# A change to a kernel

A Trainium2 kernel in raw Bass. Each change is traced through the code before it is run; then its result is given, and at the end why.

## The inputs

From the reference program:

~~~python
kernel_name = 'mk_xattn_ffn_d2_seqx_r8_c9b1b0'
~~~

The reference program's inputs, by name, type and shape:

~~~text
x: float32 [4, 512, 128]
ctx_768: float32 [4, 77, 96]
L0_xattn_Wq: float32 [128, 128]
L0_xattn_bq: float32 [128]
L0_xattn_Wk: float32 [96, 128]
L0_xattn_bk: float32 [128]
L0_xattn_Wv: float32 [96, 128]
L0_xattn_bv: float32 [128]
L0_xattn_Wo: float32 [128, 128]
L0_xattn_bo: float32 [128]
L0_ffn_Ws1: float32 [128, 64]
L0_ffn_Ws2: float32 [64, 128]
L0_ffn_W1: float32 [8, 128, 64]
L0_ffn_W2: float32 [8, 64, 128]
L0_ffn_Wr: float32 [128, 8]
L1_xattn_Wq: float32 [128, 128]
L1_xattn_bq: float32 [128]
L1_xattn_Wk: float32 [96, 128]
L1_xattn_bk: float32 [128]
L1_xattn_Wv: float32 [96, 128]
L1_xattn_bv: float32 [128]
L1_ffn_Ws: float32 [128, 8]
L1_ffn_bs: float32 [8]
L1_ffn_W1: float32 [8, 128, 512]
L1_ffn_b1: float32 [8, 512]
L1_ffn_W2: float32 [8, 512, 128]
L1_ffn_b2: float32 [8, 128]
~~~

## The kernel

This version passes the check below. Parts that the changes do not touch are left out, as marked.

~~~python
from contextlib import ExitStack
import numpy as np
import concourse.bass as bass
from concourse import mybir
F32 = mybir.dt.float32
BF16 = mybir.dt.bfloat16
F16 = mybir.dt.float16
I32 = mybir.dt.int32
U16 = mybir.dt.uint16
ALU = mybir.AluOpType
ACT = mybir.ActivationFunctionType
X = mybir.AxisListType.X
P = 128
B, T, D = 4, 512, 128
J = T // P
NT = B * J
NK, DC = 77, 96
H = 16
HD = D // H
HK = H * NK
G = 4
GH = H // G
GK = GH * NK
GC = -(-GK // P)
CW = -(-GK // GC)
CH = G * GC
WINDOW = max(c * CW % NK for c in range(GC)) + CW
GD = GH * HD
E, F = 8, 512
FC = F // P
CAP = B * T // E
SH = CAP // P
F0 = 64
EPS = 1e-5
CLAMP = 1e4
PART_MAX = 256.0
ROW = D + E
BITS = 30
HEAD_GROUPS = ((0, 6), (6, 6), (12, 4))
FAST, SLOTS = 2, CH
GROUPS = ((0, 0, 1), (0, 1, 2)) + tuple((e, 0, SH) for e in range(1, E))
NG = len(GROUPS)
WARM = 10
INDEX_GROUPS = ((0, 1), (1, 4), (4, 8))
RK = P // E
LEVELS = 6
ACT_T = B // 2
def chunk_rows(c):
    return min(CW, GK - c * CW)
def index_group(e):
    return [g for g, (e0, e1) in enumerate(INDEX_GROUPS) if e0 <= e < e1][0]
def constants():
    r = np.arange(P)
    ident = np.eye(P, dtype=np.float32)
    head_mask = (r[:, None] // HD == np.arange(H)[None]).astype(np.float32)
    part_mask = (r[:, None] % GD // HD == np.arange(GH)[None]).astype(np.float32)
    rows = np.arange(GC)[None, :, None] * CW + r[:, None, None]
    own_head = (rows // NK == np.arange(GD)[None, None] // HD) & (r[:, None, None] < CW) & (rows < GK)
    value_mask = own_head.astype(np.float32).reshape(P, GC * GD)
    slot = np.stack([r + P * s for s in range(SH)], 1).astype(np.float32)
# ... lines 61 to 63 left out
    before = (same & (r[:, None] % NT < r[None] % NT)).astype(np.float32)
# ... lines 65 to 76 left out
    level = (r[:, None] % RK + 1).astype(np.float32)
    return {"c_f32": np.concatenate([c32, own, part_mask, level], 1).copy(), "c_bf16": c16, "c_neg": neg16, "c_rows": crow,
            "c_bits": np.ascontiguousarray(cbits)}
def program(nc, a, out):
    NSTEP = BITS // FAST
    K = 1 << FAST
    with ExitStack() as ctx:
        def sb(name, shape, dt=F32):
            return ctx.enter_context(nc.sbuf_tensor(name, shape, dt))
        def sem(name):
            return ctx.enter_context(nc.semaphore(name))
        gather_rows = nc.dram_tensor("gather_rows", (B * T, ROW), F32).ap()
        psum = ctx.enter_context(nc.psum_tensor("psum", [P, 8, 512], F32))
        bank = [psum[:, i, :] for i in range(8)]
        NV = GC * GD
# ... lines 92 to 99 left out
        c16 = sb("c16", [P, 5 * P + CAP], BF16)
        neg_head = sb("neg_head", [P, HK], BF16)
        ident16, prefix, before, ones16, same16 = (c16[:, i * P:(i + 1) * P] for i in range(5))
        slots16 = c16[:, 5 * P:5 * P + CAP]
        tile_rows = sb("tile_rows", [P, E], F16)
# ... lines 105 to 114 left out
        w2 = sb("w2", [P, E, FC, D])
        b1_rows = sb("b1_rows", [E * FC, P])
        b1 = sb("b1", [P, E * FC])
        b2_rows = sb("b2_rows", [P, E, D])
        x = sb("x", [P, NT, D])
        res = sb("res", [P, NT, D])
        ctx_in = sb("ctx_in", [NK, B, DC])
        ctxT = sb("ctxT", [DC + 1, B, WINDOW])
        kT = sb("kT", [P, B, NK])
        k1T = sb("k1T", [P, B, NK])
        v1 = sb("v1", [NK, B, D])
        w_k4 = sb("w_k4", [DC + 1, G, 4, GD])
        w_q4 = sb("w_q4", [P, G, 4, GD])
        b_q4 = sb("b_q4", [P, G])
        k_parts = sb("k_parts", [P, G, B, NK], F16)
        k_stack = sb("k_stack", [P, B, G, GH, NK], F16)
        q_hi = sb("q_hi", [P, 2, T], F16)
        q_lo = sb("q_lo", [P, 2, T], F16)
        q_stack = sb("q_stack", [P, B, G, T], F16)
        v8 = sb("v8", [P, B, GC, G, GD])
        mrow = sb("mrow", [P, 2, J, H], BF16)
        mT = sb("mT", [P, 2, T], BF16)
        pT = sb("pT", [P, 2, CH, T])
        stats = sb("stats", [P, 4, J, 6])
        mv = sb("mv", [P, 5, J, 2])
        ve = sb("ve", [P, 5, J])
        rstd = sb("rstd", [P, 5, J])
        gain1 = sb("gain1", [P, NT])
        half_neg = sb("half_neg", [P, J])
        one_neg = sb("one_neg", [P, J])
        xn = sb("xn", [P, J, D])
        centre = sb("centre", [P, P])
        bq_rows = sb("bq_rows", [P, P])
        w_c = sb("w_c", [P, F0 + 2 * E])
        wq1_T = sb("wq1_T", [P, P])
        key_map = sb("key_map", [P, B, NK])
        key_bias = sb("key_bias", [P, B, NK])
        xnT = sb("xnT", [P, 4, T])
        rden = sb("rden", [P, T])
        reach = sb("reach", [P, B])
        attT = sb("attT", [P, T])
# ... lines 156 to 186 left out
        onehot = sb("onehot", [P, CAP], BF16)
        cumx = sb("cumx", [P, E, P], BF16)
        le = sb("le", [P, SH, E // 2, P], BF16)
        own_base = sb("own_base", [P, E])
        pcount = sb("pcount", [P, SH, E])
        idx = sb("idx", [P, SH, E], I32)
        xin = pT[:, 0, 0:5, :].rearrange("p a t -> p (a t)")[:, 0:E * SH * ROW].rearrange("p (e s n) -> p e s n", e=E, s=SH)
        xinT = sb("xinT", [P, 2, CAP])
        suspect = sb("suspect", [P, 6])
        scratch = xnT[:, 0, 0:E * NT]
        suspect16 = sb("suspect16", [P, 1], BF16)
        flag = sb("flag", [1, 1], I32)
        hg = pT[:, 1, 0:4, :].rearrange("p a t -> p (a t)").rearrange("p (u c n) -> p u c n", u=2, c=FC)
        y = pT[:, 1, 4:8, :].rearrange("p a t -> p (a t)").rearrange("p (e s n) -> p e s n", e=E, s=SH)
        S_ps, ST_ps = bank[0:2], bank[2:4]
        flag_ps = bank[7][0:1, 511:512]
        tail2_ps, tail1_ps, prep_ps = bank[4], bank[5:7], bank[7]
        def logits(ps):
            return ps[:, 0:J * E].rearrange("p (j e) -> p j e", j=J)
        v_ps = prep_ps[0:CW, 0:GC * D]
        mT_ps = prep_ps[0:H, 0:256].bitcast(BF16)
        O_ps, den_ps = tail1_ps
        spread_ps = [bank[0], bank[1], bank[6], bank[4]]
        level_ps = bank[6][:, 0:1]
        rank_ps = [(bank[0][:, 0:P], bank[0][:, P:2 * P]), (bank[1][:, 0:3 * P], bank[2][:, 0:3 * P]), (bank[3], bank[7])]
        row_ps = bank[4][:, 0:SH * E].rearrange("p (h e) -> p h e", h=SH)
        k4_ps, q4_ps = psum[:, 0:G, 0:B * NK], psum[:, G:2 * G, :]
        ld_x = [sem(f"ld_x{b}") for b in range(B)]
        ld_ctx, ld_c32, ld_c16, ld_kv, ld_q, ld_bo = (sem(n) for n in ("ld_ctx", "ld_c32", "ld_c16", "ld_kv", "ld_q", "ld_bo"))
        ld_neg, ld_k, ld_q0, ld_bq = sem("ld_neg"), sem("ld_k"), sem("ld_q0"), sem("ld_bq")
        ld_ffn, ld_rt, ld_rc, ld_b1, ld_b2 = (sem(n) for n in ("ld_ffn", "ld_rt", "ld_rc", "ld_b1", "ld_b2"))
        ld_w = [sem(f"ld_w{e}") for e in range(E)]
        out_base, out_add = sem("out_base"), sem("out_add")
        rows_out = [sem(f"rows_out{b}") for b in range(B)]
        got_first, got = sem("got_first"), [sem(f"got{e}") for e in range(E)]
        consts_set, ctxT_ps_done, ctxT_done = sem("consts_set"), sem("ctxT_ps_done"), sem("ctxT_done")
        w_4_done = sem("w_4_done")
        k4_ps_done, k_hi_done, k_lo_done, k_stack_done = (sem(n) for n in ("k4_ps_done", "k_hi_done", "k_lo_done", "k_stack_done"))
        q4_ps_done, q4_hi_done, q4_lo_done, b_q4_done = (sem(n) for n in ("q4_ps_done", "q4_hi_done", "q4_lo_done", "b_q4_done"))
        q_hi_done, q_lo_done = sem("q_hi_done"), sem("q_lo_done")
        q_stack_done = [sem(f"q_stack_done{b}") for b in range(B)]
# ... lines 228 to 234 left out
        q_ps_done = sem("q_ps_done")
        s_ps_done, max_done, mT_ps_done, mT_done = sem("s_ps_done"), sem("max_done"), sem("mT_ps_done"), sem("mT_done")
        st_ps_done, exp_done = sem("st_ps_done"), sem("exp_done")
        o_ps_done, attT_done = sem("o_ps_done"), sem("attT_done")
        wo_ps_done, res1_done, res0_done = sem("wo_ps_done"), sem("res1_done"), sem("res0_done")
# ... lines 240 to 256 left out
        UNITS = B + 1
        halves = ((0, J // 2, (bank[2], bank[3]), bank[5]), (J // 2, J, (bank[0], bank[1]), bank[7]))
        def units(t):
            return [(t, 0, J, tail1_ps, tail2_ps)] if t < B - 1 else [(t + k, *half) for k, half in enumerate(halves)]
        def moments(n, t):
            return n if n < 3 else 3 + t % 2
        def last_unit(t):
            return t + len(units(t))
        def tokens(dram, b):
            return dram[b].rearrange("(p j) d -> p j d", j=J)
        PREFIX = (("fetch", 4), ("rstd0", 2), ("norm0", 1), ("turn0", 1), ("turned0", 1), ("query", 1), ("queried", 1), ("score", 3))
        NAN = PREFIX + (("nan", 6),)
        TILE = PREFIX + (
            ("clip", 6), ("exp", 1), ("weigh", 4), ("weights_T", CH), ("weights_copy", GC), ("attend", CH), ("attended", 4),
            ("att_T", 1), ("att_copy", 1), ("project", 1), ("add_att", 3), ("rstd1", 2), ("norm1", 1), ("turn1", 1), ("turned1", 1),
            ("route", 1), ("top", 3), ("route_exp", 1), ("route_weights", 4))
# ... lines 273 to 279 left out
        LOADS = 32
        NAN_N, TILE_N = sum(n for _, n in NAN), sum(n for _, n in TILE)
        AFTER_NAN = LOADS + NT * NAN_N
        FLAGGED = 5
        TURNS_ALL = AFTER_NAN + FLAGGED + NT * TILE_N
        class Turns:
            def __init__(self, eng, stages, name, at):
                self.eng, self.at, self.k = eng, at + sum(n for _, n in stages[:[m for m, _ in stages].index(name)]), 0
            def __call__(self, held=True):
                self.eng.wait_ge(turn, self.at + self.k)
                if not held and self.eng is nc.vector:
                    self.eng.memset(idle[:, 0:1], 0.0)
                if not held and self.eng is nc.gpsimd:
                    self.eng.tensor_tensor(idle[:, 1:2], half_neg[:, 0:1], half_neg[:, 0:1], ALU.add)
                self.k += 1
            def end(self, ins):
                ins.then_inc(turn, 1)
        arena0, arena1 = (pT[:, u].rearrange("p c t -> p (c t)") for u in range(2))
        spans = {}
        at = 0
        for name, n in (("w", HK + CW), ("kbd", HK), ("wT", CH * P), ("x", D), ("n", D), ("nT", D), ("q", D), ("att", D), ("h", D),
                        ("v8", GC * D), ("v1", D), ("k1", NK + 1), ("row", ROW), ("stats", 6), ("mv", 2), ("ve", 1),
                        ("rstd", 1), ("m", H), ("den", H), ("lg", E), ("top", E), ("sel", E), ("a", E), ("b", E), ("one", 4)):
# ... lines 303 to 352 left out
        def layer_stats(eng, go):
            go(); go.end(eng.bn_stats(spans["stats"], spans["x"]))
            go(held=False); go.end(eng.bn_aggr(spans["mv"], spans["stats"]))
        def layer_rstd(eng, go):
            go(held=False); go.end(eng.tensor_scalar(spans["ve"], spans["mv"][:, 1:2], EPS, None, ALU.add))
            go(); go.end(eng.tensor_tensor(spans["rstd"], spans["ve"], half_neg[:, 0:1], ALU.pow))
        def normalised(eng, go, to):
            go(); go.end(eng.tensor_scalar(to, spans["x"], spans["mv"][:, 0:1], spans["rstd"], ALU.subtract, ALU.mult))
        def find_nan(eng, i):
            at = LOADS + i * NAN_N
            prefix_stages(eng, NAN, at, i)
            if eng is nc.vector:
                go = Turns(eng, NAN, "nan", at)
                w = spans["w"][:, 0:HK]
                for g, (h0, n) in enumerate(HEAD_GROUPS):
                    go(); go.end(eng.tensor_copy(w[:, h0 * NK:(h0 + n) * NK], bank[2 + g][:, 0:n * NK]))
                go(); go.end(eng.tensor_tensor(w, w, w, ALU.is_equal))
                go(); go.end(eng.tensor_reduce(spans["one"][:, 0:1], w, X, ALU.min))
                go(); go.end(eng.tensor_tensor(finite, finite, spans["one"][:, 0:1], ALU.min))
# ... lines 372 to 384 left out
        def run_tile(eng, i):
            at = AFTER_NAN + FLAGGED + i * TILE_N
            prefix_stages(eng, TILE, at, i)
            def stage(name):
                return Turns(eng, TILE, name, at)
            if eng is nc.vector:
                heads = spans["w"][:, 0:HK].rearrange("p (h k) -> p h k", h=H)
                go = stage("clip")
                go(); go.end(eng.tensor_copy(spans["v8"][0:CW], v8[0:CW, bass.ds(i // J, 1)].rearrange("p o c g d -> p (o c g d)")))
                for g, (h0, n) in enumerate(HEAD_GROUPS):
                    go(); go.end(eng.tensor_scalar(spans["w"][:, h0 * NK:(h0 + n) * NK], bank[2 + g][:, 0:n * NK], -CLAMP, CLAMP, ALU.max, ALU.min))
# ... lines 396 to 412 left out
                go(); go.end(eng.tensor_copy(spans["lg"], bank[1][:, 0:E]))
                go(held=False); go.end(eng.max(spans["top"], spans["lg"]))
                go(); go.end(eng.tensor_tensor(spans["a"][:, 0:1], spans["top"][:, 1:2], spans["top"][:, 0:1], ALU.subtract))
                go = stage("route_weights")
# ... lines 417 to 457 left out
            if eng is nc.tensor:
                go = stage("weights_T")
                for c in range(GC):
                    for g in range(G):
                        o = g * GK + c * CW
                        go(); go.end(eng.transpose(bank[5 + c][0:CW, g * P:(g + 1) * P], spans["w"][:, o:o + CW], ident))
                go = stage("attend")
                wT = spans["wT"].rearrange("p (c g t) -> p c g t", c=GC, g=G)
                for g in range(G):
                    for c in range(GC):
                        n, o = chunk_rows(c), c * D + g * GD
                        go(); go.end(eng.matmul(bank[0][:, g * GD:(g + 1) * GD], wT[0:n, c, g, :], spans["v8"][0:n, o:o + GD],
                                                start=(c == 0), stop=(c == GC - 1)))
                def turned(name, b, src, rows=P):
                    go = stage(name)
                    go(); go.end(eng.transpose(bank[b][0:rows, 0:P], src, ident))
                def product(name, to, lhsT, rhs):
                    go = stage(name)
                    go(); go.end(eng.matmul(to, lhsT, rhs, start=True, stop=True))
# ... lines 477 to 490 left out
            if eng is nc.scalar:
                def one(name, to, src, func=ACT.Copy, **more):
                    go = stage(name)
                    go(); go.end(eng.activation(to, src, func, **more))
# ... lines 495 to 497 left out
                for c in range(GC):
                    go(); go.end(eng.copy(wT[0:CW, c, :], bank[5 + c][0:CW, :]))
                one("att_copy", spans["nT"], bank[1][:, 0:P])
                one("turned1", spans["nT"], bank[0][:, 0:P])
# ... lines 502 to 505 left out
                one("queried1", spans["q"], bank[1][:, 0:P], ACT.Identity, bias=b_q[:, 1:2])
                one("exp1", spans["w"][:, 0:NK], spans["w"][:, 0:NK], ACT.Exp)
                one("weights1_copy", spans["wT"][0:NK, 0:P], bank[1][0:NK, 0:P])
                one("turned3", spans["nT"], bank[0][:, 0:P])
                one("exp2", spans["lg"], spans["lg"], ACT.Exp)
            if eng is nc.sync:
                go = stage("store")
                go()
                eng.dma_start(out.rearrange("b (p j) d -> p b j d", j=J)[:, bass.ds(i // J, 1), bass.ds(i % J, 1), :],
                              spans["x"].rearrange("p (a b d) -> p a b d", a=1, b=1)).then_inc(turn, 16)
                eng.dma_start(gather_rows.rearrange("(b p j) n -> p b j n", b=B, j=J)[:, bass.ds(i // J, 1), bass.ds(i % J, 1), :],
                              spans["row"].rearrange("p (a b d) -> p a b d", a=1, b=1)).then_inc(turn, 16)
        block = ctx.enter_context(nc.Block())
        @block.sync
        def _(sp):
            sp.dma_start(x[:, 0:J, :], tokens(a["x"], 0)).then_inc(ld_x[0], 16)
            sp.dma_start(w_q[:, 0, :], a["L0_xattn_Wq"]).then_inc(ld_q0, 16)
            sp.dma_start(x[:, J:2 * J, :], tokens(a["x"], 1)).then_inc(ld_x[1], 16)
            sp.dma_start(c16[:].bitcast(U16), a["c_bf16"]).then_inc(ld_c16, 16)
            sp.wait_ge(consts_set, 2)
            sp.dma_start(neg_head[0:H, :].bitcast(U16), a["c_neg"]).then_inc(ld_neg, 16)
            for b in range(2, B):
                sp.dma_start(x[:, b * J:(b + 1) * J, :], tokens(a["x"], b)).then_inc(ld_x[b], 16)
            for n, w in ((1, "L1_xattn_Wq"), (2, "L0_xattn_Wo")):
                sp.dma_start(w_q[:, n, :], a[w]).then_inc(ld_q, 16)
            sp.dma_start(b_q[:, 1:2], a["L1_xattn_bq"].rearrange("(d o) -> d o", o=1)).then_inc(ld_q, 16)
            sp.dma_start(bo_rows[:], a["L0_xattn_bo"].rearrange("(o d) -> o d", o=1).broadcast_to([P, D])).then_inc(ld_bo, 16)
            sp.dma_start(w_s1[:], a["L0_ffn_Ws1"]).then_inc(ld_ffn, 16)
            sp.dma_start(w_s2[:], a["L0_ffn_Ws2"]).then_inc(ld_ffn, 16)
            sp.dma_start(w_r[:, 0, :], a["L0_ffn_Wr"]).then_inc(ld_rt, 16)
            sp.dma_start(w_r[:, 1, :], a["L1_ffn_Ws"]).then_inc(ld_rt, 16)
            sp.dma_start(bs_rows[:], a["L1_ffn_bs"].rearrange("(o d) -> o d", o=1).broadcast_to([P, E])).then_inc(ld_rt, 16)
            sp.dma_start(tile_rows[:], a["c_rows"]).then_inc(ld_rc, 16)
            sp.dma_start(bit_steps[:], a["c_bits"]).then_inc(ld_rc, 16)
            sp.dma_start(b1_rows[:], a["L1_ffn_b1"].rearrange("e (c p) -> (e c) p", p=P)).then_inc(ld_b1, 16)
            sp.dma_start(b2_rows[:], a["L1_ffn_b2"].rearrange("(o e) d -> o e d", o=1).broadcast_to([P, E, D])).then_inc(ld_b2, 16)
            def stack_queries(b):
                for r, (part, split) in enumerate(((q_hi, q_hi_done), (q_hi, q_hi_done), (q_lo, q_lo_done), (q_lo, q_lo_done))):
                    if r % 2 == 0:
                        sp.wait_ge(split, b)
                    for g in range(G):
                        sp.dma_start(q_stack[r * GD:(r + 1) * GD, b, g, :],
                                     part[g * GD:(g + 1) * GD, b % 2, :]).then_inc(q_stack_done[b], 16)
# ... lines 549 to 573 left out
        def _(act):
# ... lines 575 to 579 left out
            def copy_T(n, u, ps, j0=0, j1=J):
                cols = slice(j0 * P, j1 * P)
                act.wait_ge(xnT_ps_done[n], u + 1)
                nc.scalar.copy(xnT[:, n, cols], ps[:, cols]).then_inc(xnT_done[n], 1)
# ... lines 584 to 589 left out
            ins.then_inc(ctxT_done, 1)
            copy_T(0, 0, prep_ps)
            for u in range(2):
                act.wait_ge(k4_ps_done, u + 1)
# ... lines 594 to 601 left out
            def q_high(b):
                act.wait_ge(q_ps_done, b)
                if b >= 3:
                    act.wait_ge(q_stack_done[b - 2], 256)
                nc.scalar.activation(q_hi[:, b % 2, :], prep_ps[:, :], ACT.Identity, bias=b_q[:, 0:1]).then_inc(q_hi_done, 1)
            copy_T(0, 1, prep_ps)
            q_high(1)
            def hidden(t, u, j0, j1, ps):
                cols = slice(j0 * P, j1 * P)
                act.wait_ge(hid_ps_done, u + 1)
                nc.scalar.activation(hid[:, cols], ps[1][0:F0, cols], ACT.Relu).then_inc(hid_done, 1)
                act.wait_ge(hid_done, u + 1)
                nc.scalar.activation(hid2[:, cols], hid[:, cols], ACT.Square).then_inc(hid2_done, 1)
            def weigh1(t, u, j0, j1):
                act.wait_ge(sub1_done, u + 1)
                for j in range(j0, j1):
                    ins = nc.scalar.activation(p1[:, j], p1[:, j], ACT.Exp, bias=m1[:, t % 2, j:j + 1], scale=-1.0,
                                               accum_out=den1[:, t % 2, j:j + 1])
                ins.then_inc(exp1_done, 1)
            def weights1_T(u, j0, j1, ps):
                cols = slice(j0 * P, j1 * P)
                act.wait_ge(p1T_ps_done, u + 1)
                nc.scalar.copy(p1T[:, cols], ps[0:NK, cols]).then_inc(p1T_done, 1)
            def share_exp(t, u, j0, j1):
                act.wait_ge(sub2_done, u + 1)
                nc.scalar.activation(lg[:, t % 2, j0:j1], lg[:, t % 2, j0:j1], ACT.Exp).then_inc(exp2_done, 1)
            def spread_out(t):
                act.wait_ge(spread_ps_done, t + 1)
                if t == 0:
                    act.wait_ge(o_ps_done, B - 1)
                nc.scalar.copy(spread[:, t, :], spread_ps[t]).then_inc(spread_done, 1)
            for ph in range(B):
                b = ph
                for s in range(SLOTS):
                    t = ph - 2
                    if t >= 0 and s == 0:
                        copy_T(2, t, tail2_ps)
                    act.wait_ge(st_ps_done, b * CH + s + 1)
                    if b >= 2 and s == 0:
                        act.wait_ge(o_ps_done, b - 1)
                    n = chunk_rows(s // G)
                    nc.scalar.activation(pT[0:n, b % 2, s, :], ST_ps[s % 2][0:n, :], ACT.Exp).then_inc(exp_done, 1)
                    if b + 2 < B and s == 1:
                        copy_T(0, b + 2, prep_ps)
                    if b + 2 < B and s == 2:
                        q_high(b + 2)
# ... lines 648 to 719 left out
            def experts(again):
                for k, (e, h0, h1) in enumerate(GROUPS):
                    n, rows = again * NG + k, slice(h0 * P, h1 * P)
                    act.wait_ge(xinT_ps_done, n + 1)
                    nc.scalar.copy(xinT[:, k % 2, rows], bank[k % 2][:, rows]).then_inc(xinT_done, 1)
                    if n >= 2:
                        act.wait_ge(y_ps_done, n - 1)
                    for c in range(FC):
                        act.wait_ge(h_ps_done, n * FC + c + 1)
                        nc.scalar.activation(hg[:, k % 2, c, rows], bank[2 + c][:, rows], ACT.Gelu_apprx_tanh,
                                             bias=b1[:, e * FC + c:e * FC + c + 1]).then_inc(gelu_done, 1)
            def indices(again):
                act.wait_ge(own_base_done, again + 1)
                for e in range(E):
                    ins = nc.scalar.activation(cumx[:, e, :], pre[:], ACT.Identity, bias=own_base[:, e:e + 1], scale=own[:, e:e + 1])
                    if e + 1 in [e1 for _, e1 in INDEX_GROUPS]:
                        ins.then_inc(cumx_done, 1)
# ... lines 737 to 748 left out
        def _(pe):
            def warm_head(n):
                src = k_parts[:].rearrange("p g b k -> p (g b k)")
                for _ in range(n):
                    pe.matmul(bank[2][:, :], src[:, 0:P], src[:, 0:4 * P], start=True, stop=True)
            def warm_prep(n):
                for _ in range(n):
                    pe.matmul(prep_ps[:, 2 * P:4 * P], ident16, c16[:, 0:2 * P], start=True, stop=True)
            def warm(n, b):
                for _ in range(n):
                    pe.matmul(bank[b][:, :], ident16, c16[:, 0:4 * P], start=True, stop=True)
            def warm_rows(n, b):
                for _ in range(n):
                    pe.matmul(bank[b][:, CAP:2 * CAP], ident16, c16[:, 0:2 * P], start=True, stop=True)
            def transposes(n, b, ps, j0=0, j1=J):
                src = xn if n == 0 else res[:, b * J:(b + 1) * J, :]
                for j in range(j0, j1):
                    ins = pe.transpose(ps[:, j * P:(j + 1) * P], src[:, j, :], ident)
                ins.then_inc(xnT_ps_done[n], 1)
            def prep_T(b):
                pe.wait_ge(xn_done, b + 1)
                if b == 1:
                    pe.wait_ge(q4_lo_done, 2)
                if b >= 2:
                    pe.wait_ge(mT_done, b - 1)
                if b >= 3:
                    pe.wait_ge(v8_done, b - 2)
                transposes(0, b, prep_ps)
            def prep_q(b):
                pe.wait_ge(xnT_done[0], b + 1)
                pe.matmul(prep_ps[:, :], w_q[:, 0, :], xnT[:, 0, :], start=True, stop=True).then_inc(q_ps_done, 1)
            def scores(b, j, groups=range(G)):
                if j == 0 and groups[0] == 0:
                    if b >= 1:
                        pe.wait_ge(q_stack_done[b], 256)
                    if b == 0:
                        pe.wait_ge(k_lo_done, 2)
                        warm_head(10)
                    pe.wait_ge(k_stack_done, b + 1)
                for g in groups:
                    u = (b * J + j) * G + g
                    if b == 0 and j == 0 and g % 2 == 0:
                        pe.wait_ge(q4_lo_done, g // 2 + 1)
                    if u >= 2:
                        if b == 0:
                            warm_head(1)
                        pe.wait_ge(max_done, u - 1)
                    pe.matmul(S_ps[u % 2][:, 0:GK], q_stack[:, b, g, j * P:(j + 1) * P],
                              k_stack[:, b, g].rearrange("p h k -> p (h k)"), start=True, stop=True).then_inc(s_ps_done, 1)
            def maxima_T(b, j):
                pe.wait_ge(max_done, G * (b * J + j + 1))
                if j == 0:
                    if b == 0:
                        pe.wait_ge(q_lo_done, 1)
                    pe.wait_ge(v8_done, b)
                ins = pe.transpose(mT_ps[:, j * P:(j + 1) * P], mrow[:, b % 2, j, :], ident16)
                if j == J - 1:
                    ins.then_inc(mT_ps_done, 1)
            def values(b):
                for c in range(GC):
                    o = c * CW % NK
                    ins = pe.matmul(v_ps[:, c * D:(c + 1) * D], ctxT[:, b, o:o + CW], w_kv[:, 1, :], start=True, stop=True)
                ins.then_inc(v_ps_done, 1)
            def scores_T(b, s):
                if s == 0:
                    pe.wait_ge(mT_done, b + 1)
                if b * CH + s >= 2:
                    pe.wait_ge(exp_done, b * CH + s - 1)
                c, g = s // G, s % G
                n, o = chunk_rows(c), c * CW
                pe.matmul(ST_ps[s % 2][0:n, :], k_stack[:, b, g].rearrange("p h k -> p (h k)")[:, o:o + n], q_stack[:, b, g, :],
                          start=True, stop=False)
                pe.matmul(ST_ps[s % 2][0:n, :], neg_head[:, g * GK + o:g * GK + o + n], mT[:, b % 2, :], start=False,
                          stop=True).then_inc(st_ps_done, 1)
            def attend(b, c):
                pe.wait_ge(exp_done, b * CH + (c + 1) * G)
                if c == 0:
                    pe.wait_ge(v8_done, b + 1)
                    if b >= 1:
                        warm_prep(4)
                        pe.wait_ge(res2_done, b)
                        pe.wait_ge(top0_done, b)
                n = chunk_rows(c)
                for to, of in ((O_ps, None), (den_ps, value_mask)):
                    for g in range(G):
                        lhsT = v8[0:n, b, c, g, :] if of is None else of[0:n, c, :]
                        ins = pe.matmul(to[g * GD:(g + 1) * GD, :], lhsT, pT[0:n, b % 2, c * G + g, :], start=(c == 0),
                                        stop=(c == GC - 1), tile_position=(0, g * GD))
                if c == GC - 1:
                    ins.then_inc(o_ps_done, 1)
            def spreads(t, u, j0, j1):
                pe.wait_ge(rep_done, u + 1)
                if t == B - 2:
                    pe.wait_ge(attT_done, UNITS)
                for j in range(j0, j1):
                    ins = pe.transpose(spread_ps[t][:, j * P:(j + 1) * P], rep[:, j * P:(j + 1) * P], ident)
                ins.then_inc(spread_ps_done, 1)
            def project(u, j0, j1, ps):
                pe.wait_ge(attT_done, u + 1)
                if u == 0:
                    pe.wait_ge(ld_q, 48)
                for j in range(j0, j1):
                    ins = pe.matmul(ps[1][:, j * P:(j + 1) * P], attT[:, j * P:(j + 1) * P], w_q[:, 2, :], start=True, stop=True)
                ins.then_inc(wo_ps_done, 1)
            def residual_T(n, t, u, ps, j0=0, j1=J):
                pe.wait_ge((None, res1_done, res2_done, res3_done)[n], u + 1)
                if n == 2 and t == 0:
                    pe.wait_ge(once_done, 7)
                elif n == 2 and t < B - 1:
                    pe.wait_ge(sub2_done, t)
                transposes(n, t, ps, j0, j1)
            def hidden(u, j0, j1, ps):
                cols = slice(j0 * P, j1 * P)
                pe.wait_ge(xnT_done[1], u + 1)
                pe.matmul(ps[1][0:F0, cols], w_c[:, 0:F0], xnT[:, 1, cols], start=True, stop=True).then_inc(hid_ps_done, 1)
            def route0(u, j0, j1, ps):
                for j in range(j0, j1):
                    ins = pe.matmul(logits(ps[0])[:, j, :], xnT[:, 1, j * P:(j + 1) * P], w_c[:, F0:F0 + E], start=True, stop=True)
                ins.then_inc(lg0_ps_done, 1)
            def shared(u, j0, j1, ps):
                pe.wait_ge(hid2_done, u + 1)
                for j in range(j0, j1):
                    ins = pe.matmul(ps[1][:, j * P:(j + 1) * P], hid2[:, j * P:(j + 1) * P], w_s2[:], start=True, stop=True)
                ins.then_inc(ffn_ps_done, 1)
            def scores1(t, u, j0, j1, ps):
                pe.wait_ge(xnT_done[2], u + 1)
                for j in range(j0, j1):
                    ins = pe.matmul(ps[:, j * NK:(j + 1) * NK], xnT[:, 2, j * P:(j + 1) * P], key_map[:, t, :], start=True, stop=True)
                ins.then_inc(s1_ps_done, 1)
            def weights1_T(u, j0, j1, ps):
                pe.wait_ge(exp1_done, u + 1)
                for j in range(j0, j1):
                    ins = pe.transpose(ps[0:NK, j * P:(j + 1) * P], p1[:, j, :], ident)
                ins.then_inc(p1T_ps_done, 1)
            def attend1(t, u, j0, j1, ps):
                pe.wait_ge(p1T_done, u + 1)
                for j in range(j0, j1):
                    ins = pe.matmul(ps[:, j * P:(j + 1) * P], p1T[:, j * P:(j + 1) * P], v1[:, t, :], start=True, stop=True)
                ins.then_inc(o1_ps_done, 1)
            def route1(u, j0, j1, ps):
                pe.wait_ge(xnT_done[3], u + 1)
                for j in range(j0, j1):
                    ins = pe.matmul(logits(ps)[:, j, :], xnT[:, 3, j * P:(j + 1) * P], w_c[:, F0 + E:F0 + 2 * E], start=True, stop=True)
                ins.then_inc(lg1_ps_done, 1)
# ... lines 893 to 901 left out
                ins = pe.matmul(k4_ps[:, g, :], w_k4[:, g].rearrange("p r d -> p (r d)"), ctxT[:, :, 0:NK], start=True, stop=True)
                if g % 2:
                    ins.then_inc(k4_ps_done, 1)
            pe.wait_ge(xnT_done[0], 1)
            pe.wait_ge(w_4_done, 2)
            for g in range(G):
                ins = pe.matmul(q4_ps[:, g, :], w_q4[:, g].rearrange("p r d -> p (r d)"), xnT[:, 0, :], start=True, stop=True)
                if g % 2:
                    ins.then_inc(q4_ps_done, 1)
            for j in range(J):
                scores(0, j)
                if j == 0:
                    prep_T(1)
                if j == 1:
                    prep_q(1)
                if j == 2:
                    pe.wait_ge(ld_c16, 16)
                if j >= 2:
                    maxima_T(0, j - 2)
            maxima_T(0, J - 2)
            pe.wait_ge(ld_neg, 16)
            warm_head(3)
            for ph in range(B):
                b = ph
                for s in range(SLOTS):
                    if s == 0:
                        maxima_T(b, J - 1)
                    t = ph - 2
                    if t >= 0 and s == 0:
                        residual_T(2, t, t, tail2_ps)
                    t = ph - 1
                    if t >= 0 and s < GC - 1:
                        attend(t, s + 1)
                    scores_T(b, s)
                    if b + 2 < B and s == 1:
                        prep_T(b + 2)
                    if b + 2 < B and s == 2:
                        prep_q(b + 2)
                    if b + 1 < B:
                        if b == 1 and s == 4:
                            pe.wait_ge(once_done, 6)
# ... lines 943 to 1053 left out
            def search():
                for i in range(LEVELS):
                    warm(8, 0)
                    pe.wait_ge(ge_done, i + 1)
                    if i == 0:
                        pe.wait_ge(spread_done, B - 1)
                    pe.matmul(level_ps, same16, enough[:], start=True, stop=True).then_inc(cnt_ps_done, 1)
                    if i == 0:
                        pe.transpose(bank[7][:, 0:P], prob[:].rearrange("p e t -> p (e t)"), ident).then_inc(probT_ps_done, 1)
            def threshold():
                pe.transpose(bank[7][:, 0:P], prob[:].rearrange("p e t -> p (e t)"), ident).then_inc(probT_ps_done, 1)
                for i in range(NSTEP):
                    pe.wait_ge(ge_done, LEVELS + i + 1)
                    pe.matmul(bank[6][:, 0:K], same16, count16[:], start=True, stop=True).then_inc(cnt_ps_done, 1)
# ... lines 1068 to 1135 left out
            with pe.If(pe.value_load(flag[0:1, 0:1], min_val=0, max_val=1) > 0):
# ... lines 1137 to 1143 left out
                pe.wait_ge(chosenT_done, 1)
                pe.transpose(bank[6][:, 0:P // 2].bitcast(BF16), chosenT[:], ident16)
                pe.transpose(bank[7][:, 0:P // 2].bitcast(BF16), passing[:, 0, :], ident16).then_inc(part_ps_done, 1)
                pe.wait_ge(eq_done, 1)
                pe.matmul(bank[6][:, 0:E * B], prefix, eqb, start=True, stop=True)
                pe.matmul(bank[7][:, 0:E * B], ones16, eqb, start=True, stop=True)
                pe.matmul(bank[7][:, E * B:E * B + E], ones16, gtb, start=True, stop=True).then_inc(rank_ps_done, 1)
                pe.wait_ge(chosen_done, 1)
                pe.transpose(bank[6][:, 0:P // 2].bitcast(BF16), chosen[:].rearrange("p e t -> p (e t)"), ident16).then_inc(chosenT_ps_done, 1)
                indices(1)
                experts(1)
        @block.vector
        def _(dve):
            count = [0]
            def settle(ins):
                count[0] += 1
                ins.then_inc(dve_chain, 1)
                dve.wait_ge(dve_chain, count[0])
            def ln_stats(n, t, src, j0=0, j1=J):
                for j in range(j0, j1):
                    ins = dve.bn_stats(stats[:, n, j, :], src[:, j, :])
                settle(ins)
                for j in range(j0, j1):
                    ins = dve.bn_aggr(mv[:, moments(n, t), j, :], stats[:, n, j, :])
                ins.then_inc(var_done[n], 1)
            def rtiles(b):
                return res[:, b * J:(b + 1) * J, :]
            def add_projection(t, u, j0, j1, ps):
                dve.wait_ge(wo_ps_done, u + 1)
                dve.wait_ge(res0_done, t + 1)
                stream = rtiles(t)[:, j0:j1]
                dve.tensor_tensor(stream, ps[1][:, :].rearrange("p (j d) -> p j d", j=J)[:, j0:j1], stream, ALU.add).then_inc(res1_done, 1)
            def stats1(t, u, j0, j1):
                dve.wait_ge(res1_done, u + 1)
                ln_stats(1, t, rtiles(t), j0, j1)
            def tops(t, u, j0, j1, ps):
                dve.wait_ge(lg0_ps_done, u + 1)
                for j in range(j0, j1):
                    ins = dve.max(top0[:, t * J + j, :], logits(ps[0])[:, j, :])
                ins.then_inc(top0_done, 1)
            def add_shared(t, u, j0, j1, ps):
                dve.wait_ge(ffn_ps_done, u + 1)
                dve.wait_ge(rstd_done[1], u + 1)
                for j in range(j0, j1):
                    ins = dve.scalar_tensor_tensor(res[:, t * J + j, :], ps[1][:, j * P:(j + 1) * P], gain1[:, t * J + j:t * J + j + 1],
                                                   res[:, t * J + j, :], ALU.mult, ALU.add)
                ins.then_inc(res2_done, 1)
            def stats2(t, u, j0, j1):
                dve.wait_ge(res2_done, u + 1)
                ln_stats(2, t, rtiles(t), j0, j1)
            def scale1(t, u, j0, j1, ps):
                dve.wait_ge(s1_ps_done, u + 1)
                dve.wait_ge(rstd_done[2], u + 1)
                if t == 0:
                    dve.wait_ge(once_done, 7)
                for j in range(j0, j1):
                    ins = dve.scalar_tensor_tensor(p1[:, j], ps[:, j * NK:(j + 1) * NK], rstd[:, 2, j:j + 1], key_bias[:, t, :],
                                                   ALU.mult, ALU.add)
                settle(ins)
                dve.tensor_reduce(m1[:, t % 2, j0:j1], p1[:, j0:j1], X, ALU.min).then_inc(sub1_done, 1)
            def inverse1(t, u, j0, j1):
                dve.wait_ge(exp1_done, u + 1)
                dve.reciprocal(r1[:, t % 2, j0:j1], den1[:, t % 2, j0:j1]).then_inc(r1_done, 1)
            def add_attention1(t, u, j0, j1, ps):
                dve.wait_ge(o1_ps_done, u + 1)
                dve.wait_ge(r1_done, u + 1)
                for j in range(j0, j1):
                    ins = dve.scalar_tensor_tensor(res[:, t * J + j, :], ps[:, j * P:(j + 1) * P],
                                                   r1[:, t % 2, j:j + 1], res[:, t * J + j, :], ALU.mult, ALU.add)
                ins.then_inc(res3_done, 1)
            def stats3(t, u, j0, j1):
                dve.wait_ge(res3_done, u + 1)
                if t >= 2:
                    dve.wait_ge(row_done, t - 1)
                ln_stats(3, t, rtiles(t), j0, j1)
            def scale2(t, u, j0, j1, ps):
                dve.wait_ge(lg1_ps_done, u + 1)
                dve.wait_ge(rstd_done[3], u + 1)
                l, m = lg[:, t % 2, j0:j1], lm[:, t % 2, j0:j1]
                for j in range(j0, j1):
                    ins = dve.scalar_tensor_tensor(lg[:, t % 2, j], logits(ps)[:, j, :], rstd[:, moments(3, t), j:j + 1], bs_rows[:],
                                                   ALU.mult, ALU.add)
                settle(ins)
                settle(dve.tensor_reduce(m, l, X, ALU.max))
                dve.tensor_tensor(l, l, m.unsqueeze(2).broadcast_to([P, j1 - j0, E]), ALU.subtract).then_inc(sub2_done, 1)
            def share(t, u, j0, j1):
                dve.wait_ge(exp2_done, u + 1)
                l, m = lg[:, t % 2, j0:j1], lm[:, t % 2, j0:j1]
                settle(dve.tensor_reduce(m, l, X, ALU.add))
                settle(dve.reciprocal(m, m))
                if t == B - 1:
                    dve.wait_ge(spread_ps_done, B - 1)
                    shape = [P, j1 - j0, E, RK]
                    dve.tensor_tensor(rep_rows[:, j0:j1], l.unsqueeze(3).broadcast_to(shape),
                                      m.unsqueeze(2).unsqueeze(3).broadcast_to(shape), ALU.mult).then_inc(rep_done, 1)
            def share_rows(t, u, j0, j1):
                js = slice(j0, j1)
                if t >= 2:
                    dve.wait_ge(rows_out[t - 2], 16)
                dve.tensor_tensor(xrow[:, t % 2, js, D:ROW], lg[:, t % 2, js], lm[:, t % 2, js].unsqueeze(2).broadcast_to([P, j1 - j0, E]),
                                  ALU.mult).then_inc(prob_done, 1)
                dve.wait_ge(prob_done, u + 1)
                dve.tensor_copy(prob[:, :, t * J + j0:t * J + j1].rearrange("p e j -> p j e"), xrow[:, t % 2, js, D:ROW])
            def ln0_stats(b):
                dve.wait_ge(ld_x[b], 16)
                ln_stats(0, b, x[:, b * J:(b + 1) * J, :])
            def ln0_apply(b):
                if b >= 1:
                    dve.wait_ge(xnT_ps_done[0], b)
                dve.wait_ge(rstd_done[0], b + 1)
                for j in range(J):
                    ins = dve.tensor_scalar(xn[:, j, :], x[:, b * J + j, :], mv[:, 0, j, 0:1], rstd[:, 0, j:j + 1], ALU.subtract, ALU.mult)
                ins.then_inc(xn_done, 1)
            def q_low(b):
                dve.wait_ge(q_hi_done, b)
                if b >= 3:
                    dve.wait_ge(q_stack_done[b - 2], 256)
                dve.scalar_tensor_tensor(q_lo[:, b % 2, :], prep_ps[:, :], b_q[:, 0:1], q_hi[:, b % 2, :], ALU.add,
                                         ALU.subtract).then_inc(q_lo_done, 1)
            def maxima(b, j, groups=range(G)):
                for g in groups:
                    u = (b * J + j) * G + g
                    dve.wait_ge(s_ps_done, u + 1)
                    dve.tensor_reduce(mrow[:, b % 2, j, g * GH:(g + 1) * GH], S_ps[u % 2][:, 0:GK].rearrange("p (h k) -> p h k", h=GH),
                                      X, ALU.max).then_inc(max_done, 1)
            def maxima_out(b):
                dve.wait_ge(mT_ps_done, b + 1)
                dve.tensor_copy(mT[0:H, b % 2, :], mT_ps).then_inc(mT_done, 1)
                dve.tensor_reduce(reach[:, b:b + 1], mrow[:, b % 2].rearrange("p j h -> p (j h)"), X, ALU.max,
                                  apply_absolute_value=True)
            def values_out(b):
                dve.wait_ge(v_ps_done, b + 1)
                for c in range(GC):
                    ins = dve.tensor_tensor(v8[0:CW, b, c], v_ps[:, c * D:(c + 1) * D].rearrange("p (g d) -> p g d", g=G),
                                            value_mask[0:CW, c, :].unsqueeze(1).broadcast_to([CW, G, GD]), ALU.mult)
                ins.then_inc(v8_done, 1)
            def normalise(b, u, j0, j1):
                dve.wait_ge(o_ps_done, b + 1)
                cols = slice(j0 * P, j1 * P)
                settle(dve.reciprocal(rden[:, cols], den_ps[:, cols]))
                dve.tensor_tensor(attT[:, cols], O_ps[:, cols], rden[:, cols], ALU.mult).then_inc(attT_done, 1)
            with nc.allow_low_precision("a shift of the exponent that numerator and denominator share"):
                dve.memset(one_neg[:], -1.0)
                dve.memset(half_neg[:], -0.5).then_inc(half_set, 1)
                dve.memset(ctxT[DC:DC + 1, :, :], 1.0).then_inc(consts_set, 1)
                dve.memset(mT[:], 0.0)
                dve.memset(neg_head[:], 0.0).then_inc(consts_set, 1)
                ln0_stats(0)
                dve.wait_ge(ld_k, 32)
                dve.tensor_copy(w_k4[:], w_kv[:, 0, :].rearrange("p (g d) -> p g d", g=G).unsqueeze(2).broadcast_to([DC + 1, G, 4, GD])
                                ).then_inc(w_4_done, 1)
                ln0_apply(0)
                dve.wait_ge(ld_q0, 16)
                dve.tensor_copy(w_q4[:], w_q[:, 0, :].rearrange("p (g d) -> p g d", g=G).unsqueeze(2).broadcast_to([P, G, 4, GD])
                                ).then_inc(w_4_done, 1)
                ln0_stats(1)
                dve.wait_ge(ld_bq, 16)
                for g in range(G):
                    for r in range(4):
                        ins = dve.tensor_copy(b_q4[r * GD:(r + 1) * GD, g:g + 1], b_q[g * GD:(g + 1) * GD, 0:1])
                ins.then_inc(b_q4_done, 1)
                ln0_apply(1)
                for u in range(2):
                    dve.wait_ge(k_hi_done, u + 1)
                    for r in (1, 3):
                        part = k_parts[r * GD:(r + 1) * GD, 2 * u:2 * u + 2].rearrange("p g b k -> p g (b k)")
# ... lines 1310 to 1483 left out
                    def any_false(ok, column):
                        settle(dve.tensor_reduce(suspect[:, column:column + 1], ok, X, ALU.min))
                        settle(dve.tensor_scalar(suspect[:, column:column + 1], suspect[:, column:column + 1], -1.0, 1.0, ALU.mult, ALU.add))
# ... lines 1487 to 1550 left out
        def _(pool):
            count = [0]
            def settle(ins):
                count[0] += 1
                ins.then_inc(pool_chain, 1)
                pool.wait_ge(pool_chain, count[0])
            def ln_rstd(n, t, u, j0=0, j1=J):
                js, m = slice(j0, j1), moments(n, t)
                pool.wait_ge(var_done[n], u + 1)
                settle(nc.gpsimd.tensor_scalar(ve[:, m, js], mv[:, m, js, 1], EPS, None, ALU.add))
                if n == 1:
                    nc.gpsimd.tensor_tensor(gain1[:, t * J + j0:t * J + j1], ve[:, m, js], one_neg[:, js], ALU.pow).then_inc(rstd_done[n], 1)
                else:
                    nc.gpsimd.tensor_tensor(rstd[:, m, js], ve[:, m, js], half_neg[:, js], ALU.pow).then_inc(rstd_done[n], 1)
            def rows(t, u, j0=0, j1=J):
                pool.wait_ge(rstd_done[3], u + 1)
                if t >= 2:
                    pool.wait_ge(rows_out[t - 2], 16)
                m = moments(3, t)
                for j in range(j0, j1):
                    ins = nc.gpsimd.tensor_scalar(xrow[:, t % 2, j, 0:D], res[:, t * J + j, :], mv[:, m, j, 0:1], rstd[:, m, j:j + 1],
                                                  ALU.subtract, ALU.mult)
                ins.then_inc(row_done, 1)
            def stack_keys(b):
                nc.gpsimd.tensor_tensor(k_stack[:, b], k_parts[:, :, b, :].unsqueeze(2).broadcast_to([P, G, GH, NK]),
                                        part_mask.unsqueeze(1).unsqueeze(3).broadcast_to([P, G, GH, NK]), ALU.mult).then_inc(k_stack_done, 1)
            def residual(b):
                nc.gpsimd.tensor_tensor(res[:, b * J:(b + 1) * J, :], x[:, b * J:(b + 1) * J, :],
                                        bo_rows[:].unsqueeze(1).broadcast_to([P, J, D]), ALU.add).then_inc(res0_done, 1)
            def repeat_share(t):
                pool.wait_ge(prob_done, t + 1)
                if t == 0:
                    pool.wait_ge(o_ps_done, B - 1)
                else:
                    pool.wait_ge(spread_ps_done, t)
                nc.gpsimd.tensor_copy(rep_rows, xrow[:, t % 2, :, D:ROW].unsqueeze(3).broadcast_to([P, J, E, RK])).then_inc(rep_done, 1)
# ... lines 1587 to 1631 left out
            def gather(again, e, h):
                pool.wait_ge(idx_done, again * len(INDEX_GROUPS) + index_group(e) + 1)
                nc.gpsimd.indirect_dma_start(xin[:, e, h, :], None, gather_rows, bass.IndirectOffsetOnAxis(idx[:, h, e:e + 1], 0),
                                             bounds_check=last_row, oob_is_err=False).then_inc(got_first if (e, h) == (0, 0) else got[e], 16)
            def scatter(again, e, h):
                n = again * E + e
                pool.wait_ge(y_done, again * NG + (h + 1 if e == 0 else e + 2))
                if n >= 1:
                    pool.wait_ge(out_add, 16 * SH * n)
                nc.gpsimd.indirect_dma_start(flat, bass.IndirectOffsetOnAxis(idx[:, h, e:e + 1], 0), y[:, e, h, :], None,
                                             bounds_check=last_row, oob_is_err=True, compute_op=ALU.add).then_inc(out_add, 16)
# ... lines 1643 to 1671 left out
_INS = ["x", "ctx_768", "L0_xattn_Wq", "L0_xattn_bq", "L0_xattn_Wk", "L0_xattn_bk", "L0_xattn_Wv", "L0_xattn_bv",
# ... lines 1673 to 1675 left out
def kernel(**inputs):
    import concourse.bacc as bacc
    from concourse.bass_utils import run_bass_kernel_spmd
    nc = bacc.Bacc("TRN2", target_bir_lowering=False, num_devices=1)
    arrays, args = {}, {}
    for name, v in [(n, np.ascontiguousarray(inputs[n])) for n in _INS] + list(constants().items()):
        arrays[f"in_{name}"] = v
        args[name] = nc.dram_tensor(f"in_{name}", v.shape, mybir.dt.from_np(v.dtype), kind="ExternalInput").ap()
    out = nc.dram_tensor("out_0", (B, T, D), F32, kind="ExternalOutput").ap()
    program(nc, args, out)
    r = run_bass_kernel_spmd(nc, [arrays], core_ids=[0])
    return r.results[0]["out_0"]
~~~

## The check

Each version is built for the chip and then run in the instruction-level simulator with its race detector on. The run must end, and the outputs must be finite and agree with the reference within bounds. A version can fail by a data race, a semaphore race, a deadlock, NaN or inf, wrong values, a read of memory that it has not written, or a refusal by the build. The simulator fills memory that was never written with NaN and refuses most reads of bytes that still belong to an earlier tile.

## Change 1, to the kernel above

~~~diff
--- before.py
+++ after.py
@@ -31,6 +31,7 @@
 CAP = B * T // E
 SH = CAP // P
 F0 = 64
+MASK_ROW = 32
 EPS = 1e-5
 CLAMP = 1e4
 PART_MAX = 256.0
@@ -132,7 +133,7 @@
         q_lo = sb("q_lo", [P, 2, T], F16)
         q_stack = sb("q_stack", [P, B, G, T], F16)
         v8 = sb("v8", [P, B, GC, G, GD])
-        mrow = sb("mrow", [P, 2, J, H], BF16)
+        mrow = sb("mrow", [P, 2, J, MASK_ROW], BF16)
         mT = sb("mT", [P, 2, T], BF16)
         pT = sb("pT", [P, 2, CH, T])
         stats = sb("stats", [P, 4, J, 6])
@@ -204,7 +205,7 @@
         def logits(ps):
             return ps[:, 0:J * E].rearrange("p (j e) -> p j e", j=J)
         v_ps = prep_ps[0:CW, 0:GC * D]
-        mT_ps = prep_ps[0:H, 0:256].bitcast(BF16)
+        mT_ps = prep_ps[0:2 * MASK_ROW, 0:256].bitcast(BF16)
         O_ps, den_ps = tail1_ps
         spread_ps = [bank[0], bank[1], bank[6], bank[4]]
         level_ps = bank[6][:, 0:1]
@@ -523,7 +524,8 @@
             sp.dma_start(x[:, J:2 * J, :], tokens(a["x"], 1)).then_inc(ld_x[1], 16)
             sp.dma_start(c16[:].bitcast(U16), a["c_bf16"]).then_inc(ld_c16, 16)
             sp.wait_ge(consts_set, 2)
-            sp.dma_start(neg_head[0:H, :].bitcast(U16), a["c_neg"]).then_inc(ld_neg, 16)
+            for r in (0, MASK_ROW):
+                sp.dma_start(neg_head[r:r + H, :].bitcast(U16), a["c_neg"]).then_inc(ld_neg, 16)
             for b in range(2, B):
                 sp.dma_start(x[:, b * J:(b + 1) * J, :], tokens(a["x"], b)).then_inc(ld_x[b], 16)
             for n, w in ((1, "L1_xattn_Wq"), (2, "L0_xattn_Wo")):
@@ -801,7 +803,8 @@
                     if b == 0:
                         pe.wait_ge(q_lo_done, 1)
                     pe.wait_ge(v8_done, b)
-                ins = pe.transpose(mT_ps[:, j * P:(j + 1) * P], mrow[:, b % 2, j, :], ident16)
+                for r in (0, MASK_ROW):
+                    ins = pe.transpose(mT_ps[r:r + MASK_ROW, j * P:(j + 1) * P], mrow[:, b % 2, j, :], ident16, tile_position=(0, r))
                 if j == J - 1:
                     ins.then_inc(mT_ps_done, 1)
             def values(b):
@@ -810,16 +813,19 @@
                     ins = pe.matmul(v_ps[:, c * D:(c + 1) * D], ctxT[:, b, o:o + CW], w_kv[:, 1, :], start=True, stop=True)
                 ins.then_inc(v_ps_done, 1)
             def scores_T(b, s):
+                c, g = s // G, s % G
+                n, o = chunk_rows(c), c * CW
                 if s == 0:
                     pe.wait_ge(mT_done, b + 1)
-                if b * CH + s >= 2:
-                    pe.wait_ge(exp_done, b * CH + s - 1)
-                c, g = s // G, s % G
-                n, o = chunk_rows(c), c * CW
+                if s % 2 == 0:
+                    if b * CH + s >= 1:
+                        pe.wait_ge(exp_done, b * CH + s)
+                    for k in range(2):
+                        r, head = k * MASK_ROW, (g + k) * GK + o
+                        pe.matmul(ST_ps[k][0:n, :], neg_head[r:r + H, head:head + n], mT[r:r + H, b % 2, :], start=True, stop=False,
+                                  tile_position=(r, 0))
                 pe.matmul(ST_ps[s % 2][0:n, :], k_stack[:, b, g].rearrange("p h k -> p (h k)")[:, o:o + n], q_stack[:, b, g, :],
-                          start=True, stop=False)
-                pe.matmul(ST_ps[s % 2][0:n, :], neg_head[:, g * GK + o:g * GK + o + n], mT[:, b % 2, :], start=False,
-                          stop=True).then_inc(st_ps_done, 1)
+                          start=False, stop=True).then_inc(st_ps_done, 1)
             def attend(b, c):
                 pe.wait_ge(exp_done, b * CH + (c + 1) * G)
                 if c == 0:
@@ -919,7 +925,7 @@
                 if j >= 2:
                     maxima_T(0, j - 2)
             maxima_T(0, J - 2)
-            pe.wait_ge(ld_neg, 16)
+            pe.wait_ge(ld_neg, 32)
             warm_head(3)
             for ph in range(B):
                 b = ph
@@ -1268,7 +1274,7 @@
                                       X, ALU.max).then_inc(max_done, 1)
             def maxima_out(b):
                 dve.wait_ge(mT_ps_done, b + 1)
-                dve.tensor_copy(mT[0:H, b % 2, :], mT_ps).then_inc(mT_done, 1)
+                dve.tensor_copy(mT[0:2 * MASK_ROW, b % 2, :], mT_ps).then_inc(mT_done, 1)
                 dve.tensor_reduce(reach[:, b:b + 1], mrow[:, b % 2].rearrange("p j h -> p (j h)"), X, ALU.max,
                                   apply_absolute_value=True)
             def values_out(b):
@@ -1286,7 +1292,7 @@
                 dve.memset(one_neg[:], -1.0)
                 dve.memset(half_neg[:], -0.5).then_inc(half_set, 1)
                 dve.memset(ctxT[DC:DC + 1, :, :], 1.0).then_inc(consts_set, 1)
-                dve.memset(mT[:], 0.0)
+                dve.memset(mrow[:], 0.0)
                 dve.memset(neg_head[:], 0.0).then_inc(consts_set, 1)
                 ln0_stats(0)
                 dve.wait_ge(ld_k, 32)
~~~

### Trace

1. Hunks in order.
   - A new constant `MASK_ROW = 32`.
   - `mrow` grows from `[P, 2, J, 16]` to `[P, 2, J, 32]` BF16.
   - `mT_ps` grows from rows 0:16 to rows 0:64 of bank 7, columns 0:256 fp32.
   - The load of `c_neg` becomes two DMAs, to `neg_head` rows 0:16 and 32:48, both on `ld_neg`.
   - `maxima_T` issues two transposes per `j`, to row blocks 0:32 and 32:64, with `tile_position=(0, r)`.
   - `scores_T` issues the mask products for two slots first, into banks 2 and 3, with `start=True`. The key product follows with `start=False`. The `exp_done` wait moves to even slots.
   - The `ld_neg` wait becomes 32.
   - `maxima_out` copies 64 rows.
   - The memset of `mT` is replaced by a memset of `mrow`.

2. Shapes. GK = 4·77 = 308, GC = 3, CW = 103, CH = 12, and `chunk_rows` gives 103, 103, 102. `mT_ps` is [64, 256] fp32, hence [64, 512] BF16, and `mT[0:64, b % 2, :]` is [64, 512]. A transpose takes `mrow[:, b % 2, j, :]`, [128, 32], into `mT_ps[r:r+32, j*128:(j+1)*128]`, [32, 128] BF16. The shapes agree. The growth of `mrow` is 256 bytes a partition. The full SBUF total cannot be formed, since allocations are left out.

3. Are the transposes legal? The stationary has 128 rows and 32 columns, and the outputs start at partitions 0 and 32, matching column tiles 0 and 32. The Trainium skill's TensorE page wants the column position to equal the output's start partition; it does. `attend` already uses `(0, g * GD)` with 32-column outputs. Each output row is 128 two-byte elements at an even start, so every pair fills an aligned word. The two column tiles write disjoint partitions of bank 7, and no row tile differs.

4. Who writes `mrow` columns 16:32? The reductions write `g * GH:(g + 1) * GH`, which is 0:16 only. `dve.memset(mrow[:], 0.0)` covers both `b % 2` halves and all 32 columns. It stands before `dve.memset(neg_head[:], 0.0).then_inc(consts_set, 1)`, before the `settle` waits of `ln0_stats(0)`, and before every `maxima`. PE reads after `pe.wait_ge(max_done, G * (b * J + j + 1))`, met only by later DVE instructions on a strict FIFO queue. The padding is therefore zero and ordered.

5. Does removing the `mT` memset leave an unwritten read? The readers are now `mT[r:r + H]` with r = 0 and 32, rows 0:16 and 32:48. `maxima_out` writes rows 0:64 before `mT_done`, and `scores_T` waits `mT_done >= b + 1` at s = 0. `mT` row 32+h comes from transposed column h of `mrow`, the same maxima as row h. The full-128-row reading of the old product is gone, so rows 64:128 have no printed reader.

6. `reach` reduces `mrow[:, b % 2]` flattened, now 128 elements. The added ones are zeros under an absolute maximum, so the value is unchanged.

7. `neg_head`: rows 32:48 are zeroed, then loaded after `sp.wait_ge(consts_set, 2)`. Both DMAs together give 32. Could a wait of 32 be met by part of each? The total is exactly 32, so only full completion of both meets it. That wait precedes the phase loop.

8. Mask products, b = 0, s = 0: c = 0, g = 0, n = 103, o = 0. k = 0 takes `neg_head[0:16, 0:103]` and `mT[0:16]` into bank 2; k = 1 takes `neg_head[32:48, 308:411]` and `mT[32:48]` into bank 3. At s = 1 the old columns were `1*308 + 0`, equal to 308. Middle, s = 6: c = 1, g = 2, o = 103, heads 719 and 1027, n = 103. Last, s = 10: c = 2, g = 2, o = 206, heads 822 and 1130; 1130 + 102 = 1232 = HK, in bounds. s and s+1 always share c, because G is even.

9. Is the row tile legal? Both operands start at partition r, and `(r, 0)` matches, with K = 16 inside a 32-row tile and output at partition 0. The PSUM page warns that different row tiles must not write one bank at once. The two mask products go to banks 2 and 3 respectively. The next writer of bank 2 is the full-height key product, which occupies every row group, the earlier one's included. The measured collision is between row tiles of one tiling mode, and the TensorE page has matmuls start and complete in program order. This remains the least documented adjacency, though nothing shown makes it a fault.

10. Does accumulation survive? `start=True` on n = 103 clears bits over four quadrants of bank 2 or 3 and sets its 512 columns. The key product has the same n and columns, so it adds. For the odd slot, the mask in bank 3 must outlive the work between s and s+1. The printed work there is `attend` (banks 5 and 6) and `prep_q` (bank 7); `scores` writes banks 0 and 1. `warm_head` touches bank 2, but only for b = 0 scores and before the loop. `halves` uses banks 2 and 3 for the last tile's units. The issue points of those units lie in left-out lines. The sum is commutative apart from fp32 rounding.

11. Is a bank overwritten while ACT reads? At even s the wait is `exp_done >= b*12 + s`. At b = 0, s = 0 none is needed. s = 2 waits 2, so exps 0 and 1 are finished and banks 2 and 3 are both free. s = 3 needs none: bank 3 was released at s = 2. At b = 1, s = 0 it waits 12. At b = 3, s = 10 it waits 46, which is exps 0..45. ACT starts exp s only after `st_ps_done >= b*12 + s + 1`, incremented by the key product, which completes after its mask. For an even s, PE meanwhile writes the other bank; after an odd s, the next `scores_T` waits for that exp.

12. Can the tighter wait deadlock? PE at s = 2 needs ACT exp 1. ACT first needs `st_ps_done` 1 and 2, already issued; for b ≥ 2 also `o_ps_done >= b - 1`, whose `attend` ended in phase b-1. ACT's `copy_T(0, b+2)` after exp 1 needs `prep_T` of PE slot 1. `q_high` after exp 2 needs `prep_q` of PE slot 2, and PE s = 4 waits exp 3, after that. At a phase start PE needs exp 11 of the earlier phase, which `attend(t, 2)` formerly needed one slot later. Could a tail step in an even ACT slot need PE work two slots ahead? Those steps are in left-out lines; the printed ones do not.

13. Reuse of buffers. `mT` half b%2 is rewritten at b+2 after `mT_ps_done`, which follows all `scores_T(b)` on PE in order. `mT_ps` rows 16:64 share bank 7 with `v_ps` and `prep_ps`, which already used rows 0:16 there; the waits on `v8_done` and `mT_done` cover the whole instructions, so the taller region inherits the order.

14. Weighing. Values, zero padding, counts and bank release all close on printed lines. The riskiest new access is the early mask write into bank 3, closed by `pe.wait_ge(exp_done, b * CH + s)` at even slots. What remains is the unseen tail interleaving and the row-tile adjacency. The forecast is a pass.

Verdict before the run: it passes the check (chance of passing: 82 in 100).

### Result

The version passed the check. It also gave the right result on a Trainium2 chip.

## Why change 1 passed

A near version produced NaN or inf:

~~~text
NonfiniteError: psum has 16 nan elements, 0.06510416666666666%
~~~

From that version to this one:

~~~diff
--- before.py
+++ after.py
@@ -134,5 +134,5 @@
         q_stack = sb("q_stack", [P, B, G, T], F16)
         v8 = sb("v8", [P, B, GC, G, GD])
-        mrow = sb("mrow", [P, 2, J, H], BF16)
+        mrow = sb("mrow", [P, 2, J, MASK_ROW], BF16)
         mT = sb("mT", [P, 2, T], BF16)
         pT = sb("pT", [P, 2, CH, T])
@@ -206,5 +206,5 @@
             return ps[:, 0:J * E].rearrange("p (j e) -> p j e", j=J)
         v_ps = prep_ps[0:CW, 0:GC * D]
-        mT_ps = prep_ps[0:MASK_ROW + H, 0:256].bitcast(BF16)
+        mT_ps = prep_ps[0:2 * MASK_ROW, 0:256].bitcast(BF16)
         O_ps, den_ps = tail1_ps
         spread_ps = [bank[0], bank[1], bank[6], bank[4]]
@@ -805,5 +805,5 @@
                     pe.wait_ge(v8_done, b)
                 for r in (0, MASK_ROW):
-                    ins = pe.transpose(mT_ps[r:r + H, j * P:(j + 1) * P], mrow[:, b % 2, j, :], ident16, tile_position=(0, r))
+                    ins = pe.transpose(mT_ps[r:r + MASK_ROW, j * P:(j + 1) * P], mrow[:, b % 2, j, :], ident16, tile_position=(0, r))
                 if j == J - 1:
                     ins.then_inc(mT_ps_done, 1)
@@ -1275,5 +1275,5 @@
             def maxima_out(b):
                 dve.wait_ge(mT_ps_done, b + 1)
-                dve.tensor_copy(mT[0:MASK_ROW + H, b % 2, :], mT_ps).then_inc(mT_done, 1)
+                dve.tensor_copy(mT[0:2 * MASK_ROW, b % 2, :], mT_ps).then_inc(mT_done, 1)
                 dve.tensor_reduce(reach[:, b:b + 1], mrow[:, b % 2].rearrange("p j h -> p (j h)"), X, ALU.max,
                                   apply_absolute_value=True)
@@ -1293,5 +1293,5 @@
                 dve.memset(half_neg[:], -0.5).then_inc(half_set, 1)
                 dve.memset(ctxT[DC:DC + 1, :, :], 1.0).then_inc(consts_set, 1)
-                dve.memset(mT[:], 0.0)
+                dve.memset(mrow[:], 0.0)
                 dve.memset(neg_head[:], 0.0).then_inc(consts_set, 1)
                 ln0_stats(0)
~~~

The easiest place to break is the single copy in `maxima_out`, which must span both row blocks. `dve.tensor_copy(mT[0:2 * MASK_ROW, b % 2, :], mT_ps)` reads 64 rows of bank 7. The transposes write `mT_ps[r:r + MASK_ROW, ...]`, 32 rows at 0 and 32 at 32, so every row read is freshly written for all four `j`. `mrow` is `MASK_ROW` wide and zeroed by `dve.memset(mrow[:], 0.0)`, so the padding rows hold finite zeros.

The near version transposed only `mT_ps[r:r + H, ...]`, rows 0:16 and 32:48, but copied `MASK_ROW + H`, 48 rows. The message fits: 48 × 512 BF16 elements are 24576, and 16 of them are 0.0651%. Rows 16:32 were a gap. They likely held fp32 results that `prep_q` left in the same bank through `prep_ps`, reread as BF16. A low half with all exponent bits set and a nonzero mantissa reads as NaN; about one in 256 of the gap's 4096 low halves would be 16. The message names neither the rows nor the instruction.

The original kernel copied only the 16 rows that it transposed. The rule comes from the message: the simulator refuses NaN in the PSUM operand, even though the products `mT[r:r + H, ...]` never use rows 16:32.

The trace in hindsight. The forecast was right. Steps 3, 4 and 5 together decide it: 32-column transposes at partitions 0 and 32, padding zeroed before use, and a copy of rows 0:64. The trace never says that the 32-row height itself closes the stale rows 16:32; it ranks the early mask write into bank 3 as riskiest, a real risk closed at even slots by `pe.wait_ge(exp_done, b * CH + s)`. Steps 10 and 12 rested partly on left-out tail lines; the pass settles that no simulated race or deadlock arises there. Step 9's doubt about row tiles beside a full-height product is settled for this kernel by the correct chip result, not by the simulator.

To carry over. When one copy out of PSUM spans several partition blocks, check that the writes before it cover every row between the blocks with finite data of the type read, including rows that no later product uses.
